# A change to a kernel

A Trainium2 kernel in raw Bass for eight cores. Each change is traced through the code before it is run; then its result is given, and at the end why.

## The inputs

From the reference program:

~~~python
kernel_name = 'mk_decoder_preln_d1_seqx_r2_50cb2d'
~~~

The reference program's inputs, by name, type and shape, before any split over the cores:

~~~text
x: float32 [2, 2048, 512]
ctx_768: float32 [2, 128, 384]
L0_attn_ln1_w: float32 [512]
L0_attn_ln2_w: float32 [512]
L0_attn_time_decay: float32 [512]
L0_attn_time_first: float32 [512]
L0_attn_time_mix_k: float32 [512]
L0_attn_time_mix_v: float32 [512]
L0_attn_time_mix_r: float32 [512]
L0_attn_W_key: float32 [512, 512]
L0_attn_W_value: float32 [512, 512]
L0_attn_W_recept: float32 [512, 512]
L0_attn_W_out: float32 [512, 512]
L0_attn_time_mix_k2: float32 [512]
L0_attn_time_mix_r2: float32 [512]
L0_attn_W_key2: float32 [512, 2048]
L0_attn_W_value2: float32 [2048, 512]
L0_attn_W_recept2: float32 [512, 512]
L0_xattn_Wq: float32 [512, 1024]
L0_xattn_Wk: float32 [384, 1024]
L0_xattn_Wv: float32 [384, 1024]
L0_xattn_Wo: float32 [1024, 512]
L0_xattn_bo: float32 [512]
L0_ffn_w_gate: float32 [2048, 512]
L0_ffn_w_up: float32 [2048, 512]
L0_ffn_w_down: float32 [512, 2048]
~~~

## The kernel

This version passes the check below. Parts that the changes do not touch are left out, as marked.

~~~python
import numpy as np
import concourse.bass as bass
from concourse import mybir
ALU = mybir.AluOpType
ACT = mybir.ActivationFunctionType
F32 = mybir.dt.float32
F32R = mybir.dt.float32r
BF16 = mybir.dt.bfloat16
AX_X = mybir.AxisListType.X
CORES = 8
P = 128
D = 512
KT = D // P
SEQS = 2
SEQ = 2048
PER_SEQ = CORES // SEQS
OWN = SEQ // PER_SEQ
TT = OWN // P
HALO = 2
CH = 512
PRE = (SEQ - OWN) // CH
ROWS = PRE * CH + HALO + OWN
HEADS = 16
DH = 64
CD = 384
CT = CD // P
KEYS = 128
OUTS = 1 + TT
# ... lines 29 to 32 left out
INNER = 2048
IT = INNER // P
NI = INNER // D
EPS_LN = 1e-5
EPS_RMS = 1e-6
CLIP = 20.0
E_CLIP = 485165195.40979
E_UNCLIP = 2.061153622438558e-09
# ... lines 41 to 46 stand in the diff
TILES = [list(range(KT * c, KT * c + KT)) for c in range(PRE)] + [[12, 13, 14], [15, 16]]
NTILES = 17
FIRST_OWN_TILE = 12
# ... lines 50 to 53 left out
SPLIT0 = [sum(SPLITS[:c]) for c in range(CHUNKS + 1)]
WKV_PRE, WKV_OWN = 8, 13
RING = 5
RAW = 2
PANEL = KT * D
def wkv_before(c, h):
    g, pre = 2 * c + h, 2 * PRE
    return WKV_PRE * min(g, pre) + WKV_OWN * max(0, g - pre)
# ... lines 62 to 71 left out
def wait(eng, sem, value):
    if value > 0:
        eng.wait_ge(sem, value)
def build_program(nc, t):
# ... lines 76 to 78 left out
    def fixed(name, shape, dt=F32, at=None):
        size = int(np.prod(shape[1:])) * (2 if dt == BF16 else 4)
        size = (size + 31) // 32 * 32
        if at is None:
            at = place["at"]
            place["at"] = at + size
        at = (at + 31) // 32 * 32
        return nc.alloc_sbuf_tensor_at(name, list(shape), dt, offset=at).ap(), at + size
    def small(name, shape, dt=F32):
        return fixed(name, shape, dt)[0]
    ident = small("ident", [P, P])
    identb = small("identb", [P, P], BF16)
    vec = small("vec", [P, 9, KT])
    gain = small("gain", [P, 5, KT])
    rest = small("rest", [P, 5, KT])
# ... lines 94 to 96 left out
    nothing = small("nothing", [P, 1])
# ... lines 98 to 121 left out
    SLOT = 2 * PANEL * 4
# ... lines 123 to 128 left out
    bo, _ = fixed("bo", [P, D], F32, area)
    at = work
    xi0 = at
    xi, at = fixed("tm_xi", [P, 2, KT, D], F32, at)
    hT0 = at
    hT, at = fixed("tm_hT", [P, KT, CH + 1], F32, at)
    mx0 = at
    mx, at = fixed("tm_mx", [P, 2 * KT * CH], F32, at)
    xh0 = at
    x_hi, at = fixed("tm_x_hi", [P, 2 * KT * CH], F32R, at)
    xl0 = at
    x_lo, at = fixed("tm_x_lo", [P, 2 * KT * CH], F32R, at)
    NO, NB = N[PRE], N[PRE + 1]
    ek, at = fixed("tm_ek", [P, 4 * NO], F32, at)
    ekv0 = at
    ekv, at = fixed("tm_ekv", [P, 4 * NO + 8], F32, at)
    ab0 = at
    ab, at = fixed("tm_ab", [P, 8 * NO + 16], F32, at)
    pulse, _ = fixed("tm_pulse", [P, CH], F32, at)
    yA_hi, at = fixed("tm_yA_hi", [P, KT, NO], F32R, at)
    yA_at = at
    yA_lo, at = fixed("tm_yA_lo", [P, KT, NO], F32R, at)
# ... lines 151 to 155 left out
    den = [den0, xi[:, :, KT - 1, D - NO:D]]
    er = [fixed("tm_er0", [P, 2, NO], F32, xl0 + spare_x)[0], fixed("tm_er1", [P, 2, NO], F32, er_at)[0]]
    yB_hi, yB_at = fixed("tm_yB_hi", [P, KT, NB], F32R, hT0)
    yB_lo, _ = fixed("tm_yB_lo", [P, KT, NB], F32R, yB_at)
    y_hi, y_lo = [yA_hi, yB_hi], [yA_lo, yB_lo]
    num = [fixed("tm_numA", [P, KT, NO], F32, yA_at)[0], fixed("tm_numB", [P, KT, NB], F32, yB_at)[0]]
    assert at <= nc.sbuf_usable_end, (at, nc.sbuf_usable_end)
    at = work
# ... lines 164 to 186 stand in the diff
    xa_xl, _ = fixed("xa_xl", [P, TT, D], F32, at)
    E, at = fixed("xa_E", [P, SLOTS, GH, KEYS], F32, at)
    xx0 = at
    xa_hi, at = fixed("xa_x_hi", [P, KT, OWN], F32R, xx0)
    xa_lo, at = fixed("xa_x_lo", [P, KT, OWN], F32R, at)
    q_hi, at = fixed("xa_q_hi", [P, PAIRS, OWN], F32R, at)
    q_lo, at = fixed("xa_q_lo", [P, PAIRS, OWN], F32R, at)
    assert at <= kv0, (at, kv0)
    at = work
    ff_xl, at = fixed("ff_xl", [P, TT, D], F32, at)
    xq, at = fixed("ff_xq", [P, TT, D], BF16, at)
    xqT, at = fixed("ff_xqT", [P, KT, OWN], BF16, at)
    S, at = fixed("ff_S", [P, 2, D], F32, at)
    G, at = fixed("ff_G", [P, 2, INNER], F32, at)
    hq, at = fixed("ff_hq", [P, 2, INNER], BF16, at)
    hT2, at = fixed("ff_hT", [P, IT, P], BF16, at)
    assert max(at, kv_end) <= nc.sbuf_usable_end, (at, kv_end, nc.sbuf_usable_end)
    ps = nc.alloc_psum_tensor("ps", [P, 8, D], F32).ap()
# ... lines 205 to 208 left out
    K, V, R, O, KEY0, CK, REC, KEY1, VAL0, KEY2, VAL1, KEY3, VAL2, VAL3, CV, Q0, Q1, O0, O1 = range(19)
    KEY = [KEY0, KEY1, KEY2, KEY3]
    VAL = [VAL0, VAL1, VAL2, VAL3]
# ... lines 212 to 224 left out
    MAGS_TM = 6
# ... lines 226 to 229 left out
    AFTER_KEY = [[("m", 6)], [("w", VAL1)], [("w", KEY3)], [("w", VAL2)], [("m", 7)], [("w", VAL3)], [("m", 8)],
# ... lines 231 to 237 left out
    wg, _ = fixed("ff_wg", [P, KT, INNER], BF16, ring0 + ff_slot[0] * SLOT)
    wu, _ = fixed("ff_wu", [P, KT, INNER], BF16, ring0 + ff_slot[1] * SLOT)
    wd, _ = fixed("ff_wd", [P, IT, D], BF16, ring0 + ff_slot[2] * SLOT)
# ... lines 241 to 244 left out
    ctx_k, _ = fixed("xa_ctx_k", [P, CT, HEADS * DH], F32, ring0 + (CK % RING) * SLOT)
    ctx_v, _ = fixed("xa_ctx_v", [P, CT, HEADS * DH], F32, ring0 + (CV % RING) * SLOT)
# ... lines 247 to 253 left out
    vec_in, real_in, bo_in, cT_in = sem("vec_in"), sem("real_in"), sem("bo_in"), sem("cT_in")
# ... lines 255 to 258 left out
    ck_in, cv_in = sem("ck_in"), sem("cv_in")
# ... lines 260 to 274 left out
    ek_done, ekt_done, er_done = sem("ek_done"), sem("ekt_done"), sem("er_done")
    wkv, y_done, yhi_done, ylo_done = sem("wkv"), sem("y_done"), sem("yhi_done"), sem("ylo_done")
    num_done, recip_y = sem("num_done"), sem("recip_y")
    out_done, res_done = sem("out_done"), sem("res_done")
    cm_stats, cm_scales, cm_hp_done = sem("cm_stats"), sem("cm_scales"), sem("cm_hp_done")
    base_done, cm_T_done, cm_hT_done = sem("base_done"), sem("cm_T_done"), sem("cm_hT_done")
    cm_halo_T_done, cm_shift_done = sem("cm_halo_T_done"), sem("cm_shift_done")
    cm_part_done, cm_mx_done = sem("cm_part_done"), sem("cm_mx_done")
    cm_xhi_done, cm_xlo_done = sem("cm_xhi_done"), sem("cm_xlo_done")
    part_val_done = sem("part_val_done")
    key_done, relu_done, sq_done = sem("key_done"), sem("relu_done"), sem("sq_done")
    khi_done, klo_done = sem("khi_done"), sem("klo_done")
    rec_done, gate_done = sem("rec_done"), sem("gate_done")
# ... lines 288 to 301 left out
    hq_done, hT_ready, hT2_done = sem("hq_done"), sem("hT_ready"), sem("hT2_done")
    down_done, y2_done = sem("down_done"), sem("y2_done")
    last_round, last_hq, last_hT = sem("last_round"), sem("last_hq"), sem("last_hT")
# ... lines 305 to 311 stand in the diff
    def bank(i):
        return ps[:, i, :]
    def tm_pT(c, k):
        if c == CHUNKS - 1:
            return ps[:, k // 2, k % 2 * N[c]:(k % 2 + 1) * N[c]]
        return ps[:, (0, 1, 6, 7)[k], 0:N[c]]
# ... lines 318 to 326 stand in the diff
    ctx_banks = [[bank(6), bank(2)], [bank(5), bank(6)]]
    pMean = bank(6)
    xa_pT = [bank(i) for i in (4, 3, 0, 1)]
    pQ = [bank(2), bank(7)]
    pS = [bank(i).rearrange("p (h n) -> p h n", h=GH) for i in (4, 3, 2, 7)]
    pP = [bank(i).rearrange("p (h n) -> p h n", h=GH) for i in (5, 6)]
    pW = [bank(0), bank(1)]
    xa_out = [bank(i) for i in (4, 3, 2, 7)]
    pG = [bank(0), bank(1)]
    pU = [bank(4), bank(3)]
    ff_pT = [bank(i).bitcast(BF16).rearrange("p (a n) -> p a n", n=P) for i in (5, 6)]
    pH = [bank(i).bitcast(BF16).rearrange("p (a n) -> p a n", n=P) for i in (5, 6)]
    pD = bank(2)
    CM_GROUPS = [(0, 3), (3, 4), (4, 5)]
# ... lines 341 to 356 left out
    with nc.Block() as block:
        @block.sync
        def _(sp):
            x = t["x"]
            def load_x(c):
                s = c % 2
                wait(sp, T_done, KT * (c - 1))
                r0 = START[c]
                if c == 0:
                    for i in range(KT):
                        sp.dma_start(xi[:, s, i, :], x[r0 + i * P:r0 + (i + 1) * P, :]).then_inc(x0_in[i], 16)
# ... lines 368 to 370 left out
                elif c == PRE:
                    sp.dma_start(xi[:, s, 0, :], x[r0:r0 + P, :]).then_inc(x_in[s], 16)
# ... lines 373 to 377 left out
            def load_raw(i):
                kind, n = stream[i]
                if i >= RAW:
                    k0, n0 = stream[i - RAW]
                    if k0 == "w":
                        sp.wait_ge(lo_done, place_in_order[n0] + 1)
                    elif k0 == "m":
                        sp.wait_ge(mag_done, n0 + 1)
                    else:
                        sp.wait_ge(quant_done, n0 + 1)
                src = source[n] if kind == "w" else ff_panel(n)
                sp.dma_start(raw[i % RAW][:, :, :], src).then_inc(raw_in[i % RAW], 16)
            sp.dma_start(vec[:, :, :], t["vectors"]).then_inc(vec_in, 16)
# ... lines 391 to 394 left out
            sp.dma_start(real[:, :], t["real"]).then_inc(real_in, 16)
# ... lines 396 to 402 left out
            sp.dma_start(cT[:, :, :], t["ctx_T"].rearrange("(k p) n -> p k n", p=P)).then_inc(cT_in, 16)
            early = raw_at[("w", KEY1)]
            for i in range(6, early + 1):
# ... lines 406 to 412 stand in the diff
            last = raw_at[("w", VAL3)]
            for i in range(early + 1, last + 1):
                load_raw(i)
            sp.wait_ge(*panel_used[CV - RING])
            sp.dma_start(ctx_v[:, :, :], t["w_v"].rearrange("(k p) n -> p k n", p=P)).then_inc(cv_in, 16)
            for i in range(last + 1, len(stream)):
                load_raw(i)
            for tt in range(TT):
                sp.wait_ge(y2_done, tt + 1)
                sp.dma_start(t["out"][tt * P:(tt + 1) * P, :], xt[:, 1 + tt, :]).then_inc(stored, 16)
            sp.wait_ge(stored, 16 * TT)
        @block.gpsimd
        def _(pool):
# ... lines 426 to 432 left out
            g.memset(ident[:, :], 0.0).then_inc(ident_done, 1)
# ... lines 434 to 438 left out
            g.tensor_copy(identb[:, :], ident[:, :]).then_inc(ident_done, 1)
# ... lines 440 to 467 left out
            def tm_numerators(c, h):
                pool.wait_ge(wkv, wkv_before(c, h) + WKV_OWN - 3)
                y = num[c - PRE][:, 2 * h:2 * h + 2, 0:N[c]]
                g.tensor_tensor(y, y, ab_of(c)[:, :, 0, 0:N[c]], ALU.add).then_inc(num_done, 1)
            def tm_gated(c, h):
                pair = 2 * (c - PRE) + h
                pool.wait_ge(num_done, pair + 1)
                for m in range(2):
                    pool.wait_ge(recip_y, 2 * pair + m + 1)
# ... lines 477 to 514 left out
            for a, b in CM_GROUPS:
                cm_token_scales(a, b)
            pool.wait_ge(out_done, OUTS)
            for b in (kb_hi, kb_lo):
                g.memset(b[:, :, :, :].bitcast(F32), 0.0).then_inc(kv_zeroed, 1)
            pool.wait_ge(own_in, 16)
# ... lines 521 to 526 stand in the diff
                for a, b in groups:
                    m, var = ln_mv[:, which, a:b, 0], ln_mv[:, which, a:b, 1]
                    s = [ln_sc[:, which, i, a:b] for i in range(4)]
# ... lines 530 to 536 left out
            def quantised(i):
                j = raw_at[("f", i)]
                if i < 2 * NI:
                    pool.wait_ge(*panel_used[FF_AFTER[i // NI]])
# ... lines 541 to 571 left out
            for tt in range(TT):
# ... lines 573 to 575 left out
                for n in range(2 if tt < TT - 1 else 1):
                    pool.wait_ge(hround, 2 * tt + n + 1)
                    wait(pool, hT_ready, 2 * (tt - 2) + n + 1)
# ... lines 579 to 582 left out
        def _(act):
            s = nc.scalar
            act.wait_ge(vec_in, 16)
            s.activation(ew[:, :], vec[:, DECAY, :], ACT.Exp).then_inc(rate_done, 1)
            act.wait_ge(clip_done, 1)
            s.activation(ew[:, :], ew[:, :], ACT.Exp, scale=-1.0).then_inc(ew_done, 1)
            def weight_high(n):
                i = raw_at[("w", n)]
                act.wait_ge(raw_in[i % RAW], 16 * (i // RAW + 1))
                if n >= RING:
                    act.wait_ge(*panel_used[n - RING])
                s.activation(w_hi[n % RING][:, :, :], raw[i % RAW][:, :, :], ACT.Copy).then_inc(hi_done, 1)
            def tm_normalise(c):
                act.wait_ge(scale_done, c + 1)
                for i, tile in enumerate(TILES[c]):
# ... lines 598 to 601 left out
                    s.activation(xi[:, c % 2, i, :], xi[:, c % 2, i, :], ACT.Identity, bias=sc[:, 3, tile:tile + 1],
                                 scale=sc[:, 2, tile:tile + 1]).then_inc(hp_done, 1)
# ... lines 604 to 639 left out
            def tm_exponentials(c, m):
                n, h = N[c], m // 2
                act.wait_ge(k_done, KT * c + m + 1)
                if m % 2 == 0 and c:
                    act.wait_ge(wkv, wkv_before(c - 1, h) + WKV_PRE if c < PRE else wkv_before(PRE, 0) if c == PRE else
                                wkv_before(c - 1, h) + WKV_OWN)
                s.activation(ek_pair(c, h)[:, m % 2, :], pK[m % 2][:, 0:n], ACT.Exp).then_inc(ek_done, 1)
                if c >= PRE:
                    s.activation(ekt[h][:, m % 2, 0:n], pK[m % 2][:, 0:n], ACT.Exp,
                                 bias=vec[:, FIRST, m:m + 1]).then_inc(ekt_done, 1)
            def tm_receptance(c, m):
                if c >= PRE:
                    act.wait_ge(r_done, KT * (c - PRE) + m + 1)
                    s.activation(er[m // 2][:, m % 2, 0:N[c]], pR[m % 2][:, 0:N[c]], ACT.Exp,
                                 scale=-1.0).then_inc(er_done, 1)
            def magnitudes(i):
                j = raw_at[("m", i)]
                act.wait_ge(raw_in[j % RAW], 16 * (j // RAW + 1))
                w = raw[j % RAW][:, :, :].rearrange("p k n -> p (k n)")
                s.activation(w, w, ACT.Abs, accum_out=sums[:, i // NI, i % NI:i % NI + 1]).then_inc(mag_done, 1)
            def tm_y_high(c, h):
                for m in range(2):
                    k = 2 * h + m
                    act.wait_ge(y_done, KT * (c - PRE) + k + 1)
                    s.activation(y_hi[c - PRE][:, k, 0:N[c]], num[c - PRE][:, k, 0:N[c]], ACT.Copy).then_inc(yhi_done, 1)
# ... lines 665 to 673 left out
            mags = iter(range(MAGS_TM))
# ... lines 675 to 700 left out
            tm_receptance(c, 3)
            c = PRE + 1
            tm_highs(c, 1)
# ... lines 704 to 775 stand in the diff
                for tt in range(a, b):
                    s.activation(xa_xl[:, tt, :], xt[:, 1 + tt, :], ACT.Identity, bias=ln_sc[:, 0, 1, tt:tt + 1],
                                 scale=ln_sc[:, 0, 0, tt:tt + 1]).then_inc(xa_norm_done, 1)
            for k in range(KT):
                act.wait_ge(xa_T_done, k + 1)
                s.activation(xa_hi[:, k, :], xa_pT[k], ACT.Copy).then_inc(xa_hi_done, 1)
            weight_high(O1)
            kv_high(1)
            def q_high(i):
                act.wait_ge(q_done, i + 1)
                s.activation(q_hi[:, i, :], pQ[i % 2], ACT.Copy, scale=SCALE).then_inc(qhi_done, 1)
# ... lines 787 to 794 left out
            def p_high(u):
                gq, tt = u // TT, u % TT
                act.wait_ge(pT_done, u + 1)
                if u == 0:
                    act.wait_ge(*panel_used[Q1])
                if tt == 0:
                    wait(act, pv_done, 2 * (gq - 1))
                s.activation(p_hi[gq % 2][:, :, tt * P:(tt + 1) * P], pP[u % 2], ACT.Copy).then_inc(phi_done, 1)
            def o_high(i):
                act.wait_ge(pv_done, i + 1)
                s.activation(q_hi[:, i, :], pW[i % 2], ACT.Copy).then_inc(ohi_done, 1)
            def raise_late(i):
# ... lines 807 to 810 left out
                s.activation(w, w, ACT.Identity, bias=magic[:, :],
                             scale=mean[:, i // NI, 1:2]).then_inc(late_up, 1)
# ... lines 813 to 827 left out
            def ff_normalise(tt):
                act.wait_ge(ff_scales, 4 * (tt + 1))
                s.activation(ff_xl[:, tt, :], xt[:, 1 + tt, :], ACT.Identity, bias=ln_sc[:, 1, 1, tt:tt + 1],
                             scale=ln_sc[:, 1, 0, tt:tt + 1]).then_inc(ff_norm_done, 1)
            def ff_scale_x(tt):
                act.wait_ge(xscale, XSC * (tt + 1))
                s.activation(ff_xl[:, tt, :], ff_xl[:, tt, :], ACT.Identity, bias=magic[:, :],
                             scale=xs[:, 2, tt:tt + 1]).then_inc(xround, 1)
# ... lines 836 to 847 left out
            def scale_h(tt):
                act.wait_ge(hscale, 4 * (tt + 1))
                for n in range(2 if tt < TT - 1 else 1):
                    hs_ = slice(n * INNER // 2, (n + 1) * INNER // 2)
                    s.activation(G[:, tt % 2, hs_], G[:, tt % 2, hs_], ACT.Identity, bias=magic[:, :],
                                 scale=hs[:, tt % 2, 2:3]).then_inc(hround, 1)
# ... lines 854 to 871 left out
        def _(dve):
# ... lines 873 to 897 left out
            def weight_low(n):
                i = raw_at[("w", n)]
                dve.wait_ge(hi_done, place_in_order[n] + 1)
                v.tensor_tensor(w_lo[n % RING][:, :, :], raw[i % RAW][:, :, :],
                                w_hi[n % RING][:, :, :].bitcast(F32), ALU.subtract).then_inc(lo_done, 1)
# ... lines 903 to 1063 left out
            for a, b in CM_GROUPS:
                for j in range(a, b):
                    tm_residual(j)
                dve.wait_ge(res_done, b)
                for j in range(a, b):
                    cm_stat.mark(v.bn_stats(st[:, j, :], xt[:, j, :]))
# ... lines 1070 to 1143 stand in the diff
            mlink = Chain(dve, mean_link)
            weight_low(Q1)
            dve.wait_ge(total_done, 3)
            mlink.mark(v.tensor_scalar(mean[:, :, 0], pMean[:, 0:3], 1.0 / (D * INNER), FLOOR, ALU.mult, ALU.max))
# ... lines 1148 to 1150 left out
            weight_low(O0)
# ... lines 1152 to 1160 left out
            for tt in range(TT):
                dve.wait_ge(val_done, tt + 1)
                dve.wait_ge(gate_done, tt + 1)
                v.tensor_tensor(cm_acc[tt], gate[:, tt, :], cm_acc[tt], ALU.mult).then_inc(gv_done, 1)
                dve.wait_ge(base_done, tt + 1)
# ... lines 1166 to 1199 left out
            def p_low(u):
                cols = slice(u % TT * P, (u % TT + 1) * P)
# ... lines 1202 to 1336 left out
        def _(pe):
# ... lines 1338 to 1352 left out
            def tm_project(c, m, i, out, signal):
                cols = slice(m * P, (m + 1) * P)
# ... lines 1355 to 1372 left out
            def tm_values(c, m):
# ... lines 1374 to 1376 left out
                if m % 2 == 0 and g >= 2:
                    pc, ph = (c, 0) if m else (c - 1, 1)
                    pe.wait_ge(wkv, wkv_before(pc, ph) + (6 if pc >= PRE else WKV_PRE - 1))
                tm_project(c, m, 1, pV[:, m % 2, :], v_done)
            def tm_receptance(c, m):
# ... lines 1382 to 1384 left out
                wait(pe, er_done, KT * (c - PRE) + m - 1)
                tm_project(c, m, 2, pR[m % 2], r_done)
            def tm_output(j, ks):
                c, o = OUT_COLUMN[j]
                yh, yl = y_hi[c - PRE], y_lo[c - PRE]
                if j == 3:
                    pe.wait_ge(ek_done, KT * CHUNKS)
# ... lines 1392 to 1420 left out
            pe.wait_ge(er_done, 2 * KT)
            pe.wait_ge(part_done, SPLIT0[CHUNKS])
            def context(part, b):
                if part == 0:
                    for i in range(4):
                        m = 4 * b + i
                        for k in range(CT):
                            ins = mm(ctx_banks[0][b][:, i * KEYS:(i + 1) * KEYS],
                                     ctx_k[:, k, m * P:(m + 1) * P], cT[:, k, :], start=k == 0, stop=k == CT - 1)
                else:
                    for k in range(CT):
                        ins = mm(ctx_banks[1][b], cT[:, k, :], ctx_v[:, k, b * D:(b + 1) * D], start=k == 0,
                                 stop=k == CT - 1)
# ... lines 1434 to 1500 stand in the diff
                        for a, w in ((k_hi[1], wh), (k_lo[1], wh), (k_hi[1], wl)):
                            ins = mm(cm_pR[tt], a[:, k, cols], w[:, k, :], start=i == 0, stop=i == 3 * KT - 1)
                            i += 1
                    ins.then_inc(rec_done, 1)
            def cm_values(n):
                pe.wait_ge(lo_done, place_in_order[VAL[n]] + 1)
                if n == 0:
                    pe.wait_ge(kv_done, 4)
                    pe.wait_ge(gate_done, TT)
                wh, wl = w_hi[VAL[n] % RING], w_lo[VAL[n] % RING]
                kh, kl = k_hi[n % 2], k_lo[n % 2]
                for tt in range(TT):
                    if n == 3 and tt == 2:
                        pe.wait_ge(consts_done, 1)
                        pe.wait_ge(sums_done, 3)
                        for i in range(3):
                            mm(pMean[:, i:i + 1], ones[:, :], sums[:, i, 4:5], start=True,
                               stop=True).then_inc(total_done, 1)
                    cols = slice(tt * P, (tt + 1) * P)
# ... lines 1520 to 1526 stand in the diff
                    if n == 3:
# ... lines 1528 to 1536 stand in the diff
            cm_values(1)
            cm_keys(3)
            cm_values(2)
            cm_values(3)
            def xa_transposes(a, b):
                pe.wait_ge(xa_norm_done, b)
                for k in range(KT):
                    for tt in range(a, b):
                        ins = transpose(xa_pT[k][:, tt * P:(tt + 1) * P], xa_xl[:, tt, k * P:(k + 1) * P], ident[:, :])
                    if b == TT:
                        ins.then_inc(xa_T_done, 1)
            pe.wait_ge(cv_in, 16)
            for b in range(2):
# ... lines 1550 to 1556 stand in the diff
            def queries(i):
                q = Q0 if i < KT else Q1
                wh, wl = w_hi[q % RING], w_lo[q % RING]
# ... lines 1560 to 1563 left out
                wait(pe, qlo_done, i - 1)
                cols = slice(i % KT * P, (i % KT + 1) * P)
# ... lines 1566 to 1573 left out
            def scores(u):
# ... lines 1575 to 1580 left out
                wait(pe, exp_done, u - 3)
                if u in (2, 3):
                    pe.wait_ge(qlo_done, PAIRS + u - 3)
                cols = slice(tt * P, (tt + 1) * P)
# ... lines 1585 to 1590 left out
            def probabilities(u):
                pe.wait_ge(prob_done, u + 1)
                wait(pe, plo_done, u - 1)
# ... lines 1594 to 1596 left out
            def weighted(i):
                gq, p = i // 2, i % 2
                pe.wait_ge(plo_done, TT * (gq + 1))
                wait(pe, olo_done, i - 1)
# ... lines 1601 to 1606 left out
            def output(tt, pairs):
                cols = slice(tt * P, (tt + 1) * P)
                for i in pairs:
                    pe.wait_ge(olo_done, i + 1)
                    w = O0 if i < KT else O1
                    wh, wl = w_hi[w % RING], w_lo[w % RING]
# ... lines 1613 to 1638 left out
            def transpose_x(tt):
                pe.wait_ge(xq_done, tt + 1)
                pe.wait_ge(plo_done, UNITS)
                wait(pe, xqT_done, tt - 1)
# ... lines 1643 to 1647 left out
            def gate_up(tt, n):
# ... lines 1649 to 1655 left out
                cols, ns = slice(tt * P, (tt + 1) * P), slice(n * D, (n + 1) * D)
                wait(pe, silu_done, i - 1)
# ... lines 1658 to 1660 left out
                wait(pe, prod_done, i - 1)
# ... lines 1662 to 1664 left out
            def transpose_h(tt):
                for n in range(2):
# ... lines 1667 to 1671 left out
                    wait(pe, hT2_done, 2 * tt + n - 1)
# ... lines 1673 to 1676 left out
            def down(tt):
                wait(pe, y2_done, tt)
                pe.wait_ge(x2_done, 3)
                pe.wait_ge(quant_done, 3 * NI)
                for k in range(IT):
                    if k == IT // 2 and tt == TT - 1:
                        pe.wait_ge(last_hT, 1)
                    elif k % (IT // 2) == 0:
                        pe.wait_ge(hT2_done, 2 * tt + k // (IT // 2) + 1)
# ... lines 1686 to 1696 left out
                if tt:
                    down(tt - 1)
            transpose_h(TT - 1)
# ... lines 1700 to 1705 stand in the diff
    for h in range(2):
        rows = slice(h * DH, (h + 1) * DH)
        if part == 0:
            src = bank[rows, :].rearrange("p (m n) -> p m n", n=KEYS)
            blocks.append((kb_hi[rows, pairs, h, :], kb_lo[rows, pairs, h, :], src))
        else:
            src = bank.rearrange("p (m n) -> p m n", n=P)[:, :, rows]
# ... lines 1713 to 1727 left out
def kernel(**inputs):
# ... lines 1729 to 1754 left out
    context = np.asarray(inputs["ctx_768"])
    in_maps = []
    for core in range(CORES):
# ... lines 1758 to 1773 left out
~~~

## The check

Each version is built for the chip and then run in the instruction-level simulator with its race detector on. The run must end, and the outputs must be finite and agree with the reference within bounds. A version can fail by a data race, a semaphore race, a deadlock, NaN or inf, wrong values, a read of memory that it has not written, or a refusal by the build. The simulator fills memory that was never written with NaN and refuses most reads of bytes that still belong to an earlier tile.

## Change 1, to the kernel above

~~~diff
--- before.py
+++ after.py
@@ -41,6 +41,7 @@
 MAGIC = 1.5 * 2.0 ** 23
 FLOOR = 1e-5
 SCALE = DH ** -0.5
+HALF = OWN // 2
 N = [CH] * PRE + [HALO + OWN // 2, OWN // 2]
 CHUNKS = len(N)
 START = [sum(N[:c]) for c in range(CHUNKS)]
@@ -164,23 +165,23 @@
     cm_hp, _ = fixed("cm_hp", [P, 5, D], F32, at)
     x_own, _ = fixed("x_own", [P, TT, D], F32, at)
     gate, _ = fixed("cm_gate", [P, TT, D], F32, at)
-    at += 5 * D * 4
+    rl, at = fixed("cm_rl", [P, 2, OWN], F32, at + 5 * D * 4)
+    at = max(at, hT0)
+    k_hi, k_lo = [None, None], [None, None]
+    k_lo[0], at = fixed("cm_k_lo0", [P, KT, OWN], F32R, at)
     cmx_hi, at = fixed("cm_x_hi", [P, KT, OWN], F32R, at)
     cmx_lo, at = fixed("cm_x_lo", [P, KT, OWN], F32R, at)
-    k0 = at
-    k_hi, k_lo = [None, None], [None, None]
-    for i in range(2):
-        k_hi[i], at = fixed(f"cm_k_hi{i}", [P, KT, OWN], F32R, at)
-        k_lo[i], at = fixed(f"cm_k_lo{i}", [P, KT, OWN], F32R, at)
-    rl, at = fixed("cm_rl", [P, 2, OWN], F32, at)
-    cm_hT, mx_at = fixed("cm_hT", [P, KT, OWN + 1], F32, k0)
-    cm_mx = [fixed(f"cm_mx{i}", [P, OWN], F32, mx_at + i * OWN * 4)[0] for i in range(3)]
-    cm_mx += [fixed(f"cm_mx{i + 3}", [P, OWN], F32, at - 2 * OWN * 4 + i * OWN * 4)[0] for i in range(2)]
-    assert mx_at + 3 * OWN * 4 <= k0 + 2 * KT * OWN * 4
-    CMX = len(cm_mx)
+    k_hi[0], at = fixed("cm_k_hi0", [P, KT, OWN], F32R, at)
+    k_hi[1], at = fixed("cm_k_hi1", [P, KT, OWN], F32R, at)
+    k_lo[1], at = fixed("cm_k_lo1", [P, KT, OWN], F32R, at)
+    kv0 = at
     kv0 = at
     kb_hi, at = fixed("xa_kb_hi", [P, PAIRS, 2, KEYS], F32R, kv0)
     kb_lo, at = fixed("xa_kb_lo", [P, PAIRS, 2, KEYS], F32R, at)
+    CMX = 2 * KT
+    cm_hT, mx_at = fixed("cm_hT", [P, KT, OWN + 1], F32, at)
+    cm_mx, mx_end = fixed("cm_mx", [P, CMX, HALF], F32, mx_at)
+    assert mx_end <= nc.sbuf_usable_end
     vb_hi, at = fixed("xa_vb_hi", [P, PAIRS, 2, P], F32R, at)
     vb_lo, kv_end = fixed("xa_vb_lo", [P, PAIRS, 2, P], F32R, at)
     at = work
@@ -305,7 +306,7 @@
     panel_used = {K: (k_done, KT * CHUNKS), V: (v_done, KT * CHUNKS), R: (r_done, 2 * KT), O: (out_done, OUTS),
                   CK: (ctx_done, 2), REC: (rec_done, TT), CV: (ctx_done, 4), Q0: (q_done, KT), Q1: (q_done, PAIRS)}
     for n in range(4):
-        panel_used[KEY[n]] = (key_done, KT * (n + 1))
+        panel_used[KEY[n]] = (key_done, KT * (n + 2))
         panel_used[VAL[n]] = (part_val_done, n + 1) if n < 3 else (val_done, TT)
     LNW, DECAY, FIRST, MIXES = 0, 1, 2, 3
     LNW2, MIXES2 = 6, 7
@@ -318,9 +319,9 @@
     pK = [bank(2), bank(3)]
     pV = ps[:, 4:6, :]
     pR = [bank(6), bank(7)]
-    pOut = [bank(i) for i in (7, 0, 1, 2, 3)]
-    cm_halo = bank(4)
-    cm_pT = [bank(i) for i in (5, 0, 1, 7)]
+    pOut = [bank(i) for i in (7, 0, 1, 2, 6)]
+    cm_halo = bank(3)
+    cm_pT = [[bank(b)[:, i * HALF:(i + 1) * HALF] for b in bs for i in range(2)] for bs in ((5, 7), (0, 1))]
     cm_pK = [bank(4), bank(3)]
     cm_pR = [bank(i) for i in (5, 7, 0, 1)]
     cm_acc = [bank(i) for i in (0, 1, 2, 7)]
@@ -406,7 +407,7 @@
                 load_raw(i)
             sp.wait_ge(*panel_used[CK - RING])
             sp.dma_start(ctx_k[:, :, :], t["w_k"].rearrange("(k p) n -> p k n", p=P)).then_inc(ck_in, 16)
-            sp.wait_ge(cm_T_done, KT)
+            sp.wait_ge(cm_T_done, 2 * KT)
             r0 = PRE * CH + HALO
             sp.dma_start(x_own[:, :, :], x[r0:r0 + OWN, :].rearrange("(t p) f -> p t f", p=P)).then_inc(own_in, 16)
             sp.dma_start(bo[:, :], t["bias"]).then_inc(bo_in, 16)
@@ -521,6 +522,7 @@
             for tt in range(TT):
                 pool.wait_ge(cm_hp_done, tt + 2)
                 g.tensor_tensor(xt[:, 1 + tt, :], xt[:, 1 + tt, :], x_own[:, tt, :], ALU.add).then_inc(base_done, 1)
+            pool.wait_ge(cm_xlo_done, 4 * KT)
             for b in (vb_hi, vb_lo):
                 g.memset(b[:, :, :, :].bitcast(F32), 0.0).then_inc(kv_zeroed, 1)
             def layernorm_scales(which, groups, stat, chain):
@@ -704,72 +706,88 @@
             tm_highs(c, 2)
             tm_exponentials(c, 0)
             tm_exponentials(c, 1)
+            for i in mags:
+                magnitudes(i)
             tm_receptance(c, 0)
             tm_receptance(c, 1)
-            magnitudes(next(mags))
             tm_y_high(c - 1, 0)
             tm_exponentials(c, 2)
             tm_exponentials(c, 3)
             tm_receptance(c, 2)
             tm_receptance(c, 3)
-            magnitudes(next(mags))
             tm_y_high(c - 1, 1)
-            magnitudes(next(mags))
+            weight_high(REC)
+            weight_high(KEY1)
             tm_y_high(c, 0)
             tm_y_high(c, 1)
-            weight_high(REC)
-            for gi, (a, b) in enumerate(CM_GROUPS):
+            def cm_normalise(gi):
                 act.wait_ge(cm_scales, 4 * (gi + 1))
-                for j in range(a, b):
+                for j in range(*CM_GROUPS[gi]):
                     s.activation(cm_hp[:, j, :], xt[:, j, :], ACT.Copy,
                                  scale=cm_sc[:, 0, j:j + 1]).then_inc(cm_hp_done, 1)
-            def cm_part(n):
-                wait(act, cm_xlo_done, n - CMX + 1)
-                s.activation(cm_mx[n % CMX][:, :], cm_pT[n % KT], ACT.Copy,
+            def cm_part(half_, n):
+                i = 2 * KT * half_ + n
+                wait(act, cm_xlo_done, i - CMX + 1)
+                s.activation(cm_mx[:, n, :], cm_pT[half_][n % KT], ACT.Copy,
                              scale=gain[:, 3 + n // KT, n % KT:n % KT + 1]).then_inc(cm_part_done, 1)
-            def cm_high(n):
-                act.wait_ge(cm_mx_done, n + 1)
+            def cm_high(half_, n):
+                act.wait_ge(cm_mx_done, 2 * KT * half_ + n + 1)
                 dest = cmx_hi if n < KT else k_hi[1]
-                s.activation(dest[:, n % KT, :], cm_mx[n % CMX][:, :], ACT.Copy).then_inc(cm_xhi_done, 1)
-            for n in range(KT + 2):
-                if n < KT:
-                    act.wait_ge(cm_T_done, n + 1)
-                    s.activation(cm_hT[:, n, 1:OWN + 1], cm_pT[n], ACT.Copy,
-                                 scale=vec[:, LNW2, n:n + 1]).then_inc(cm_hT_done, 1)
-                    cm_part(n)
-                if n >= 2:
-                    cm_high(n - 2)
-            for n in range(KT):
-                cm_part(KT + n)
+                s.activation(dest[:, n % KT, half_ * HALF:(half_ + 1) * HALF], cm_mx[:, n, :],
+                             ACT.Copy).then_inc(cm_xhi_done, 1)
+            def cm_transposed(half_):
+                o = 1 + half_ * HALF
+                for n in range(KT + 2):
+                    if n < KT:
+                        act.wait_ge(cm_T_done, KT * half_ + n + 1)
+                        s.activation(cm_hT[:, n, o:o + HALF], cm_pT[half_][n], ACT.Copy,
+                                     scale=vec[:, LNW2, n:n + 1]).then_inc(cm_hT_done, 1)
+                        cm_part(half_, n)
+                    if n >= 2:
+                        cm_high(half_, n - 2)
             def kv_high(part):
                 act.wait_ge(kv_zeroed, 2 * part + 2)
                 for b in range(2):
                     act.wait_ge(ctx_done, 2 * part + b + 1)
                     for hi, _, src in context_blocks(part, b, ctx_banks[part][b], kb_hi, kb_lo, vb_hi, vb_lo):
                         s.activation(hi, src, ACT.Copy).then_inc(kv_hi_done, 1)
-            def cm_k_high(m):
-                act.wait_ge(sq_done, m + 1)
+            def cm_k_high(j):
+                act.wait_ge(sq_done, j + 1)
+                m, cols, r = key_block(j, rl)
                 if m == KT:
                     act.wait_ge(rec_done, TT)
                 if m >= 2 * KT and m % KT == 0:
                     act.wait_ge(*panel_used[VAL[m // KT - 2]])
-                s.activation(k_hi[m // KT % 2][:, m % KT, :], rl[:, m % 2, :], ACT.Copy).then_inc(khi_done, 1)
+                s.activation(k_hi[m // KT % 2][:, m % KT, cols], r, ACT.Copy).then_inc(khi_done, 1)
+            cm_normalise(0)
+            cm_transposed(0)
+            cm_normalise(1)
+            cm_normalise(2)
             for n in range(KT, 2 * KT):
-                cm_high(n)
-            weight_high(KEY1)
+                cm_part(0, n)
+            for n in range(KT, 2 * KT):
+                cm_high(0, n)
+            cm_transposed(1)
+            for n in range(KT, 2 * KT):
+                cm_part(1, n)
+            for j in range(KT):
+                cm_k_high(j)
+            for n in range(KT, 2 * KT):
+                cm_high(1, n)
             weight_high(VAL0)
-            for m in range(IT):
-                cm_k_high(m)
-                for kind, n in AFTER_KEY[m - KT] if m >= KT else ():
+            for j in range(KT, 2 * KT):
+                cm_k_high(j)
+            act.wait_ge(base_done, TT)
+            for tt in range(TT):
+                act.wait_ge(rec_done, tt + 1)
+                s.activation(gate[:, tt, :], cm_pR[tt], ACT.Sigmoid).then_inc(gate_done, 1)
+                if tt == 1:
+                    kv_high(0)
+            weight_high(KEY2)
+            for m in range(KT, IT):
+                cm_k_high(m + KT)
+                for kind, n in AFTER_KEY[m - KT]:
                     weight_high(n) if kind == "w" else magnitudes(n)
-                if m == KT - 1:
-                    act.wait_ge(base_done, TT)
-                    for tt in range(TT):
-                        act.wait_ge(rec_done, tt + 1)
-                        s.activation(gate[:, tt, :], cm_pR[tt], ACT.Sigmoid).then_inc(gate_done, 1)
-                        if tt == 1:
-                            kv_high(0)
-                    weight_high(KEY2)
             s.activation(nothing[:, :], zero[:, 0:1], ACT.Exp)
             for gi, (a, b) in enumerate(LN_GROUPS):
                 act.wait_ge(xa_scales, 4 * (gi + 1))
@@ -1070,74 +1088,82 @@
                 cm_stat.settle()
                 for j in range(a, b):
                     cm_stat.mark(v.bn_aggr(cm_mv[:, j, :], st[:, j, :]))
-            weight_low(REC)
             dve.wait_ge(cm_halo_T_done, 1)
             v.tensor_tensor(cm_hT[:, :, 0], cm_halo.rearrange("p (k n) -> p k n", k=KT)[:, :, HALO - 1],
                             vec[:, LNW2, :], ALU.mult).then_inc(cm_shift_done, 1)
             dve.wait_ge(cm_shift_done, 1)
-            def cm_low(n):
-                dve.wait_ge(cm_xhi_done, n + 1)
+            def cm_low(half_, n):
+                dve.wait_ge(cm_xhi_done, 2 * KT * half_ + n + 1)
                 hi, lo = (cmx_hi, cmx_lo) if n < KT else (k_hi[1], k_lo[1])
-                v.tensor_tensor(lo[:, n % KT, :], cm_mx[n % CMX][:, :], hi[:, n % KT, :].bitcast(F32),
+                cols = slice(half_ * HALF, (half_ + 1) * HALF)
+                v.tensor_tensor(lo[:, n % KT, cols], cm_mx[:, n, :], hi[:, n % KT, cols].bitcast(F32),
                                 ALU.subtract).then_inc(cm_xlo_done, 1)
-            def cm_mix(n):
-                k = n % KT
-                dve.wait_ge(cm_hT_done, k + 1)
-                dve.wait_ge(cm_part_done, n + 1)
-                a = cm_mx[n % CMX][:, :]
-                v.scalar_tensor_tensor(out=a, in0=cm_hT[:, k, 0:OWN], scalar=rest[:, 3 + n // KT, k:k + 1], in1=a,
+            def cm_mix(half_, n):
+                k, o = n % KT, half_ * HALF
+                dve.wait_ge(cm_hT_done, KT * half_ + k + 1)
+                dve.wait_ge(cm_part_done, 2 * KT * half_ + n + 1)
+                a = cm_mx[:, n, :]
+                v.scalar_tensor_tensor(out=a, in0=cm_hT[:, k, o:o + HALF], scalar=rest[:, 3 + n // KT, k:k + 1], in1=a,
                                        op0=ALU.mult, op1=ALU.add).then_inc(cm_mx_done, 1)
-            cm_mix(0)
-            cm_mix(1)
-            for n in range(2, KT):
-                cm_low(n - 2)
-                cm_mix(n)
-            cm_low(KT - 2)
-            cm_low(KT - 1)
-            for n in range(KT, 2 * KT - 1):
-                cm_mix(n)
             def kv_low(part):
                 for b in range(2):
                     dve.wait_ge(kv_hi_done, 4 * part + 2 * b + 2)
                     for hi, lo, src in context_blocks(part, b, ctx_banks[part][b], kb_hi, kb_lo, vb_hi, vb_lo):
                         v.tensor_tensor(lo, src, hi.bitcast(F32), ALU.subtract).then_inc(kv_done, 1)
-            def cm_relu(m):
-                dve.wait_ge(key_done, m + 1)
-                if m < 2:
-                    dve.wait_ge(cm_xlo_done, KT + m)
-                if m >= 2:
-                    dve.wait_ge(klo_done, m - 1)
-                r = rl[:, m % 2, :]
-                v.tensor_scalar(r, cm_pK[m % 2], 0.0, None, ALU.max).then_inc(relu_done, 1)
-                dve.wait_ge(relu_done, m + 1)
+            def cm_relu(j):
+                dve.wait_ge(key_done, j + 1)
+                m, cols, r = key_block(j, rl)
+                if j >= KT:
+                    dve.wait_ge(klo_done, j - 3 if j < 2 * KT else j - 1)
+                v.tensor_scalar(r, key_block(j, cm_pK)[2], 0.0, None, ALU.max).then_inc(relu_done, 1)
+                dve.wait_ge(relu_done, j + 1)
                 v.tensor_tensor(r, r, r, ALU.mult).then_inc(sq_done, 1)
-            def cm_k_low(m):
-                dve.wait_ge(khi_done, m + 1)
+            def cm_k_low(j):
+                dve.wait_ge(khi_done, j + 1)
+                m, cols, r = key_block(j, rl)
                 i = m // KT % 2
-                v.tensor_tensor(k_lo[i][:, m % KT, :], rl[:, m % 2, :], k_hi[i][:, m % KT, :].bitcast(F32),
+                v.tensor_tensor(k_lo[i][:, m % KT, cols], r, k_hi[i][:, m % KT, cols].bitcast(F32),
                                 ALU.subtract).then_inc(klo_done, 1)
-            for m in range(IT):
-                cm_relu(m)
-                if m < 2:
-                    cm_low(KT + 2 * m)
-                    if m == 0:
-                        cm_mix(2 * KT - 1)
-                    cm_low(KT + 2 * m + 1)
-                if m == 1:
-                    weight_low(KEY1)
-                if m == 2:
+            def cm_mixed(half_, part):
+                ns = range(part * KT, part * KT + KT)
+                for n in ns:
+                    cm_mix(half_, n)
+                    if n - 2 in ns:
+                        cm_low(half_, n - 2)
+                for n in ns[-2:]:
+                    cm_low(half_, n)
+            cm_mixed(0, 0)
+            weight_low(REC)
+            cm_mixed(0, 1)
+            for j in range(KT):
+                cm_relu(j)
+            cm_mixed(1, 0)
+            weight_low(KEY1)
+            for n in range(KT, 2 * KT):
+                cm_mix(1, n)
+            for j in range(KT):
+                cm_k_low(j)
+            for n in range(KT, 2 * KT):
+                cm_low(1, n)
+            for j in range(KT, 2 * KT):
+                cm_relu(j)
+                if j == KT + 1:
                     weight_low(VAL0)
+                if j > KT:
+                    cm_k_low(j - 1)
+            cm_k_low(2 * KT - 1)
+            kv_low(0)
+            for m in range(KT, IT):
+                cm_relu(m + KT)
                 if m == KT:
                     weight_low(KEY2)
                 for kind, n in AFTER_KEY[m - 1 - KT] if m > KT else ():
                     if kind == "w":
                         weight_low(n)
                 if m % KT:
-                    cm_k_low(m - 1)
+                    cm_k_low(m + KT - 1)
                 if m % KT == KT - 1:
-                    cm_k_low(m)
-                if m == KT - 1:
-                    kv_low(0)
+                    cm_k_low(m + KT)
             for n in range(3):
                 dve.wait_ge(mag_done, NI * (n + 1))
                 v.tensor_reduce(sums[:, n, 4:5], sums[:, n, 0:4], AX_X, ALU.add).then_inc(sums_done, 1)
@@ -1434,67 +1460,58 @@
                 ins.then_inc(ctx_done, 1)
             for j in range(3):
                 tm_output(j, range(KT))
-            pe.wait_ge(cT_in, 16)
-            pe.wait_ge(ck_in, 16)
-            pe.wait_ge(er_done, 2 * KT)
-            context(0, 0)
             for ks in (range(2), range(2, KT)):
                 for j in range(3, OUTS):
                     tm_output(j, ks)
-            def cm_transposes(a, b):
-                pe.wait_ge(cm_hp_done, b)
+            def cm_transposes(half_):
                 for k in range(KT):
-                    for j in range(max(a, 1), b):
-                        ins = transpose(cm_pT[k][:, (j - 1) * P:j * P], cm_hp[:, j, k * P:(k + 1) * P], ident[:, :])
-                    if b == OUTS:
-                        ins.then_inc(cm_T_done, 1)
-            pe.wait_ge(cm_hp_done, 1)
-            pe.wait_ge(wkv, wkv_before(CHUNKS - 1, 1) + WKV_OWN)
-            for k in range(KT):
-                ins = transpose(cm_halo[:, k * P:(k + 1) * P], cm_hp[:, 0, k * P:(k + 1) * P], ident[:, :])
-            ins.then_inc(cm_halo_T_done, 1)
-            cm_transposes(*CM_GROUPS[0])
-            pe.wait_ge(res_done, OUTS)
-            for a, b in CM_GROUPS[1:]:
-                cm_transposes(a, b)
-            context(0, 1)
-            def cm_key_hi(wh, wl, m, k):
+                    for i in range(2):
+                        ins = transpose(cm_pT[half_][k][:, i * P:(i + 1) * P],
+                                        cm_hp[:, 1 + 2 * half_ + i, k * P:(k + 1) * P], ident[:, :])
+                    ins.then_inc(cm_T_done, 1)
+            def cm_key_hi(wh, wl, j, k):
+                m, tokens, _ = key_block(j, rl)
                 cols = slice(m % KT * P, (m % KT + 1) * P)
                 for w in (wh, wl):
-                    mm(cm_pK[m % 2], w[:, k, cols], cmx_hi[:, k, :], start=k == 0 and w is wh, stop=False)
-            def cm_key_lo(wh, m, k):
+                    mm(key_block(j, cm_pK)[2], w[:, k, cols], cmx_hi[:, k, tokens], start=k == 0 and w is wh, stop=False)
+            def cm_key_lo(wh, j, k):
+                m, tokens, _ = key_block(j, rl)
                 cols = slice(m % KT * P, (m % KT + 1) * P)
-                return mm(cm_pK[m % 2], wh[:, k, cols], cmx_lo[:, k, :], start=False, stop=k == KT - 1)
-            def cm_first_keys():
+                return mm(key_block(j, cm_pK)[2], wh[:, k, cols], cmx_lo[:, k, tokens], start=False, stop=k == KT - 1)
+            def cm_first_keys(half_):
                 pe.wait_ge(lo_done, place_in_order[KEY0] + 1)
-                pe.wait_ge(cm_shift_done, 1)
                 wh, wl = w_hi[KEY0 % RING], w_lo[KEY0 % RING]
-                for k in range(KT):
-                    pe.wait_ge(cm_xhi_done, k + 1)
-                    for m in range(2):
-                        cm_key_hi(wh, wl, m, k)
-                for m in range(2):
+                for m0 in (0, 2):
+                    js = (KT * half_ + m0, KT * half_ + m0 + 1)
+                    if half_:
+                        pe.wait_ge(relu_done, js[1] - 3)
                     for k in range(KT):
-                        if m == 0:
-                            pe.wait_ge(cm_xlo_done, k + 1)
-                        ins = cm_key_lo(wh, m, k)
-                    ins.then_inc(key_done, 1)
-            def cm_keys(n, first=0):
+                        if m0 == 0:
+                            pe.wait_ge(cm_xhi_done, 2 * KT * half_ + k + 1)
+                        for j in js:
+                            cm_key_hi(wh, wl, j, k)
+                    for j in js:
+                        for k in range(KT):
+                            if j == KT * half_:
+                                pe.wait_ge(cm_xlo_done, 2 * KT * half_ + k + 1)
+                            ins = cm_key_lo(wh, j, k)
+                        ins.then_inc(key_done, 1)
+            def cm_keys(n):
                 pe.wait_ge(lo_done, place_in_order[KEY[n]] + 1)
                 wh, wl = w_hi[KEY[n] % RING], w_lo[KEY[n] % RING]
-                for m in range(KT * n + first, KT * n + KT):
-                    wait(pe, relu_done, m - 1)
+                for j in range(KT * n + KT, KT * n + 2 * KT):
+                    pe.wait_ge(relu_done, j - 1)
                     for k in range(KT):
-                        cm_key_hi(wh, wl, m, k)
+                        cm_key_hi(wh, wl, j, k)
                     for k in range(KT):
-                        ins = cm_key_lo(wh, m, k)
+                        ins = cm_key_lo(wh, j, k)
                     ins.then_inc(key_done, 1)
-            def cm_receptance():
+            def cm_receptance(half_):
                 pe.wait_ge(lo_done, place_in_order[REC] + 1)
-                pe.wait_ge(cm_xlo_done, 2 * KT)
-                pe.wait_ge(cm_part_done, 2 * KT)
+                pe.wait_ge(cm_xlo_done, 2 * KT * (half_ + 1))
+                pe.wait_ge(cm_part_done, 2 * KT * (half_ + 1))
                 wh, wl = w_hi[REC % RING], w_lo[REC % RING]
-                for tt in range(TT):
+                for tt in range(2 * half_, 2 * half_ + 2):
                     i = 0
                     cols = slice(tt * P, (tt + 1) * P)
                     for k in range(KT):
@@ -1520,7 +1537,7 @@
                     for k in range(KT):
                         m = KT * n + k
                         if tt == 0:
-                            pe.wait_ge(klo_done, m + 1)
+                            pe.wait_ge(klo_done, max(m + KT + 1, 2 * KT))
                         for i, (a, w) in enumerate(((kh, wh), (kl, wh), (kh, wl))):
                             ins = mm(cm_acc[tt], a[:, k, cols], w[:, k, :], start=m == 0 and i == 0,
                                      stop=m == IT - 1 and i == 2)
@@ -1528,9 +1545,25 @@
                         ins.then_inc(val_done, 1)
                 if n < 3:
                     ins.then_inc(part_val_done, 1)
-            cm_first_keys()
-            cm_keys(0, 2)
-            cm_receptance()
+            pe.wait_ge(wkv, wkv_before(CHUNKS - 1, 1) + WKV_OWN)
+            pe.wait_ge(cm_hp_done, 1)
+            for k in range(KT):
+                ins = transpose(cm_halo[:, k * P:(k + 1) * P], cm_hp[:, 0, k * P:(k + 1) * P], ident[:, :])
+            ins.then_inc(cm_halo_T_done, 1)
+            pe.wait_ge(cm_hp_done, 3)
+            cm_transposes(0)
+            pe.wait_ge(cm_shift_done, 1)
+            cm_first_keys(0)
+            pe.wait_ge(cm_hp_done, OUTS)
+            cm_transposes(1)
+            pe.wait_ge(cT_in, 16)
+            pe.wait_ge(ck_in, 16)
+            pe.wait_ge(res_done, OUTS)
+            context(0, 0)
+            cm_receptance(0)
+            context(0, 1)
+            cm_first_keys(1)
+            cm_receptance(1)
             cm_keys(1)
             cm_values(0)
             cm_keys(2)
@@ -1550,7 +1583,7 @@
                 if b:
                     pe.wait_ge(mean_done, 1)
                 context(1, b)
-            pe.wait_ge(relu_done, IT)
+            pe.wait_ge(relu_done, IT + KT)
             pe.wait_ge(x1_done, 2)
             for a, b in LN_GROUPS:
                 xa_transposes(a, b)
@@ -1700,6 +1733,14 @@
             down(TT - 1)
 def stats_after(c):
     return 2 * sum(len(TILES[i]) for i in range(c + 1))
+def key_block(j, pair):
+    if j < 2 * KT:
+        half_, m = divmod(j, KT)
+        at = j // 2 % 2 * HALF
+        return m, slice(half_ * HALF, (half_ + 1) * HALF), part_of(pair, j % 2)[:, at:at + HALF]
+    return j - KT, slice(0, OWN), part_of(pair, j % 2)
+def part_of(pair, i):
+    return pair[i] if isinstance(pair, list) else pair[:, i, :]
 def context_blocks(part, b, bank, kb_hi, kb_lo, vb_hi, vb_lo):
     blocks = []
     pairs = slice(4 * b, 4 * b + 4)
~~~

### Trace

1. The hunks, in order.
- `HALF` = 256.
- SBUF layout: `rl`, `k_lo[0]`, `cmx_hi/lo`, `k_hi`, `k_lo[1]`, `kb_*`, `cm_hT` and `cm_mx` (8 × 256 columns) move.
- `panel_used[KEY[n]]` becomes `KT * (n + 2)`.
- Banks: `pOut[4]` 3→6, `cm_halo` 4→3, `cm_pT` becomes two half-banks per bank (5, 7 for half 0; 0, 1 for half 1).
- SP waits `cm_T_done` 8.
- Pool waits `cm_xlo_done` 16 before the `vb` memsets.
- ACT: magnitudes and `weight_high(KEY1)` move earlier; the channel mix is split in two halves.
- DVE: the same split, with `cm_relu`/`cm_k_low` indexed by j = 0..19.
- PE: transposes, first keys and receptance are split; the value waits change.
- `key_block` and `part_of` are new.

2. Space, in bytes from `work`. `rl` is 10240..14336 and `hT0` is 16384. From `hT0`: `k_lo[0]` 0..8192, `cmx_hi` ..16384, `cmx_lo` ..24576, `k_hi[0]` ..32768, `k_hi[1]` ..40960, `k_lo[1]` ..49152, `kb` ..65536, `cm_hT` ..73744, `cm_mx` about 73760..81952. The time-mix layout ends at `yA_lo`: 57376+4128+4160+8320+4128+4128 = 82240. The new end is below that, so it fits.

3. Does `cm_mx` overwrite `yA_hi`/`yA_lo` (73984..82240) while PE reads them? `cm_part(0, 0)` waits for `cm_T_done` 1. That increment follows all `tm_output` calls on PE, and the Trainium skill (TensorE) states that matmuls complete in program order. Closed. The `vb` memset over `cm_hT`/`cm_mx` waits for `cm_xlo_done` 16, after the last `cm_low`, whose inputs follow the last mix. Closed.

4. Bank reuse from earlier users. Is `pOut[4]` = bank 6 free of `pR[0]`? `pe.wait_ge(er_done, 2 * KT)` stands ahead of the outputs. Closed. Half 0 of `cm_pT` uses bank 7, formerly `pOut[0]`; `cm_hp_done` 3 follows the residuals of group (0, 3). Banks 0 and 1 held `pOut[1]` and `pOut[2]`, also in that group. Bank 3 passes from halo to keys behind `cm_shift_done`. `context(0, 0)` and `context(0, 1)` in banks 6 and 2 follow `res_done` 5. Receptance in 5 and 7 follows `cm_part_done` 8, and in 0 and 1 follows 16. All close.

5. Mixing counts. `cm_part(1, 0)` has i = 8 and waits for `cm_xlo_done` 1; i = 15 waits for 8. High increments run (0,0..7), (1,0..7), so `cm_low(1, 0)` waits for 9 and gets `cm_high(1, 0)`. `cm_mix(1, 0)` reads `cm_hT` columns 256..511; column 256 comes from half 0, written earlier on ACT's FIFO. Closed.

6. Relu and key counts. j = 0..3 occupy the four half-slots of `rl`. j = 4 waits for `klo_done` 1, j = 7 for 4, j = 8 for 7 (blocks 4 and 6 lowered), j = 9 for 8. On PE, j = 4,5 waits for `relu_done` 2; j = 6,7 for 4; j = 8 for 7; j = 9 for 8. `key_done` totals 20, and `KEY0` is released at 8, `KEY1` at 12. `cm_values(0)` waits for `klo_done` 8, and m = 4 waits for 9. `k_hi[1]` is rewritten at j = 8 after `rec_done` 4. By bytes, these close.

7. Cycle between engines? ACT runs `cm_transposed(0)`, normalises groups 1 and 2, finishes half 0, then `cm_transposed(1)` and `cm_k_high(0..3)`. DVE runs the half 0 mixes, relu 0..3, `cm_mixed(1, 0)`, the second mixes and only then `cm_k_low(0..3)`. PE issues first keys of half 0 before waiting for `cm_hp_done` 5, which ACT reaches with no need of relu. No cycle is visible. The moved magnitudes and `KEY1` depend on the stream order, which is left out; their relative order on ACT is kept.

8. Is each transposed half-bank quiet on PE when ACT reads it? PE runs, for k = 0..3, two transposes into `cm_pT[half_][k]`, then `ins.then_inc(cm_T_done, 1)`. The layout comprehension gives k = 0 bank 5 columns 0..255, k = 1 bank 5 columns 256..511, k = 2 and 3 bank 7. ACT's first trip is `act.wait_ge(cm_T_done, KT * half_ + n + 1)`: with half 0 and n = 0 the value is 1. It then reads bank 5 columns 0..255 into `cm_hT`, and again in `cm_part(0, 0)`. At value 1, PE is free to write k = 1 in bank 5, on the same 128 partitions. PE has no wait between k = 0 and k = 1, and ACT waits for only one increment. Nothing orders the pair. The same holds for k = 2 against 3 (value 3, bank 7), and in half 1 for values 5 and 7 in banks 0 and 1.

The old `cm_pT` gave every k its own bank, so this pairing is new. The Trainium skill (PSUM) says that two engines on one bank × quadrant at once collide even at disjoint columns, and asks for ordering by bank rather than by address.

9. Do the key halves have the same exposure? `key_block` puts j = 0 in bank 4 columns 0..255 and j = 2 in bank 4 columns 256..511; j = 1 and 3 share bank 3. In `cm_first_keys(0)` the only relu wait is under `if half_:`, so it is absent. After j = 0's `key_done` 1, DVE's `cm_relu(0)` may read bank 4, while PE finishes j = 1 and starts j = 2 in bank 4. No wait separates them. Likewise j = 3 writes bank 3 against `cm_relu(1)`. In half 1, j = 6 waits for `relu_done` 4 while relu 4 of the same bank may be running. The old `wait(pe, relu_done, m - 1)` kept a bank to one user.

The accumulated values themselves survive: `start` for j = 2 clears only written-bits, and j = 0's group is already closed.

10. Forecast. Byte ranges, counts and memory reuse hold, so wrong values or a hang are not indicated. The first fault met is PE's k = 1 transpose into bank 5 against ACT's read of k = 0 there, unordered on every schedule; the key halves in banks 4 and 3 follow. The remaining doubt is whether the detector treats disjoint columns of one bank as a conflict. A bank conflict is the forecast.

Verdict before the run: it fails with a data race (chance of passing: 37 in 100).

### Result

The version failed with a data race.

~~~text
PsumBankConflict: PSUM bank conflict (core 0): Activation READ(ps) and the earlier PE WRITE(ps) both use PSUM bank 5, partitions 0-31, and nothing orders them: the earlier instruction is PE instruction #712 and engine Activation is only synchronized with PE instructions through #710.
Prior Instruction I-3530 :  PE Matmult out=[dt.float32@ps_set+2944:[[4096, 128], [1, 128]]] in=[dt.float32@ident_49_set:[[128, 128], [1, 128]], dt.float32@cm_hp_116_set+1152:[[2560, 128], [1, 128]]] start_tensor_calc=True stop_tensor_calc=True is_transpose=True tile_size=(128, 128) tile_position=(0, 0)  update:S[cm_T_done]++1
Current Instruction I-925 : ACT Activation wait:S[cm_T_done]>=1 out=[dt.float32@cm_hT_128_set+1:[[2052, 128], [1, 256]]] in=[dt.float32@ps_set+2560:[[4096, 128], [1, 256]], 0, dt.float32@vec_51_set+24:[[36, 128], [1, 1]], 0] func=ActivationFunctionType.Copy  update:S[cm_hT_done]++1
~~~

## Trying a fix

Step 8 found it: Activation I-925 waits for `cm_T_done` 1 while PE I-3530 writes the other half of bank 5. This repair orders whole banks. Step 9's slip in `cm_first_keys` is mended too, and there j = 4 also meets relu 2.

~~~diff
--- before.py
+++ after.py
@@ -740,5 +740,5 @@
                 for n in range(KT + 2):
                     if n < KT:
-                        act.wait_ge(cm_T_done, KT * half_ + n + 1)
+                        act.wait_ge(cm_T_done, KT * half_ + n // 2 * 2 + 2)
                         s.activation(cm_hT[:, n, o:o + HALF], cm_pT[half_][n], ACT.Copy,
                                      scale=vec[:, LNW2, n:n + 1]).then_inc(cm_hT_done, 1)
@@ -1484,6 +1484,5 @@
                 for m0 in (0, 2):
                     js = (KT * half_ + m0, KT * half_ + m0 + 1)
-                    if half_:
-                        pe.wait_ge(relu_done, js[1] - 3)
+                    wait(pe, relu_done, js[0])
                     for k in range(KT):
                         if m0 == 0:
~~~

ACT now reads a transposed bank only after both its halves are written. Before key pairs at j = 2, 4 and 6, PE waits for `relu_done` 2, 4 and 6, so each earlier read of banks 4 and 3 is over. The new waits close no visible cycle: relu 0 and 1 need half 0's mixes, not j = 2, and relu 4 and 5 need `klo_done` 1 and 2. A hidden second fault in the moved memory is the main remaining risk. Chance of passing: 84 in 100.

The patched version passed the check.

The run confirms the patch as a whole; the key-bank wait was not tested alone, and the patched version was not run on a chip. It cures both pairings. But "there j = 4 also meets relu 2" is false: PE's wait for `cm_xhi_done` 9 already follows relu 3 through `cm_mix(1, 0)`, so the 4 is redundant. Given up are ACT's read beside PE's second block, j = 2, 3 beside relu 0, 1, and j = 6, 7 beside relu 4, 5.

## Why change 1 failed

The deciding rule is in the Trainium skill (PSUM): two engines on one bank × quadrant must be ordered, whatever the columns. The original kernel had the same `n + 1` wait, but its `cm_pT` over banks 5, 0, 1 and 7 gave each k its own bank. A chip would be harmed where the accesses meet: that page measures a TensorE write against a ScalarE read as a collision, at disjoint columns too, with mostly wrong read data.

The trace in hindsight. The forecast was right, and step 8 decided it. The doubt in step 10 about disjoint columns is settled: the detector reports them. Step 7 rested partly on the left-out stream order. The patched version leaves that order alone and did not deadlock.

The pairings of step 9 follow from the printed waits, j = 2 and 3 against relu 0 and 1 and j = 6 and 7 against relu 4 and 5, but no run reported them. The patched version orders them.

To carry over. When a change packs two blocks into one PSUM bank, check that any two accesses by different engines to the same bank and 32-partition quadrant are ordered, in one direction or the other, even where they touch different blocks. A count per block does not by itself order the accesses to a later block.
